# A change to a kernel

A Trainium2 kernel in raw Bass. Each change is traced through the code before it is run; then its result is given, and at the end why.

## The inputs

From the reference program:

~~~python
kernel_name = 'mk_cond_resid_d2_seqx_r8_5d1e61'
~~~

The reference program's inputs, by name, type and shape:

~~~text
x: float32 [32, 32, 512]
itok_Bx16_0_63: int32 [32, 16]
itok_B_207_1644: int32 [32]
itok_B_0_7: int32 [32]
L0_cond_Wq: float32 [4096, 512]
L0_cond_Wk: float32 [1024, 512]
L0_cond_Wv: float32 [1024, 512]
L0_cond_Wo: float32 [512, 4096]
L0_cond_q_norm_w: float32 [128]
L0_cond_k_norm_w: float32 [128]
L0_cond_k_cache: float32 [64, 32, 8, 128]
L0_cond_v_cache: float32 [64, 32, 8, 128]
L1_cond_W: float32 [512, 512]
L1_cond_Wr: float32 [8, 512]
L1_cond_A: float32 [8, 16, 512]
L1_cond_B: float32 [8, 512, 16]
~~~

## The kernel

This version passes the check below. Parts that the changes do not touch are left out, as marked.

~~~python
from contextlib import ExitStack
import concourse.bass as bass
from concourse import mybir
ALU = mybir.AluOpType
ACT = mybir.ActivationFunctionType
AX = mybir.AxisListType
F32 = mybir.dt.float32
F32R = mybir.dt.float32r
I32 = mybir.dt.int32
BF16 = mybir.dt.bfloat16
P = 128
BATCH, SEQ, HID = 32, 32, 512
D, HQ, HK = 128, 32, 8
PAGES, PSIZE, NPP = 64, 32, 16
L = NPP * PSIZE
REP = HQ // HK
GK = 2
GROUPS = HK // GK
TILES = BATCH * SEQ // P
ROWS = P // SEQ
PAIRS = ROWS * GK
# ... lines 22 to 24 left out
KEYS = L + SEQ
SLOTS = 4
HALVES = 10
PARTS = GROUPS * HALVES + 4
NBLK = 3
GQ = GK * REP
# ... lines 31 to 39 left out
def walk(eng, body):
    def group(g, final):
        body(g, 0, final)
        with eng.Fori(1, TILES - 2) as t:
            body(g, t, final)
        body(g, TILES - 2, final)
        body(g, TILES - 1, final)
    with eng.Fori(0, GROUPS - 1) as g:
        group(g, False)
    group(GROUPS - 1, True)
def program(nc, xT, x, kv, wqkv, wo, block_table, seqlens, lang, qw, kw, inv_freq, w1T, aT, bT, out, y_dram):
# ... lines 51 to 57 stand in the diff
    kT_dram = nc.dram_tensor("kT_pages", (GROUPS * PAGES, D, 2 * GK * PSIZE), F32, kind="Internal").ap()
    kT_bytes = kT_dram.rearrange("q d n -> (q d n)").bitcast(U8)
    page_dram = nc.dram_tensor("page_bytes", (GROUPS * TILES, ROWS * NPP), I32, kind="Internal").ap()
    mask_dram = nc.dram_tensor("mask_rows", (BATCH, KEYS), BF16, kind="Internal").ap()
    ctx = ExitStack()
    with ctx:
        sb = lambda n, s, d=F32: ctx.enter_context(nc.sbuf_tensor(n, s, d))
        pb = lambda n, s: ctx.enter_context(nc.psum_tensor(n, s, F32))
        sem = lambda n: ctx.enter_context(nc.semaphore(n))
        w_hi = sb("w_hi", [P, NBLK, KC, 512], F32R)
        w_lo = sb("w_lo", [P, NBLK, KC, 512], F32R)
# ... lines 69 to 74 left out
        raw = sb("raw", [P, 512])
        rope_u = sb("rope_u", [P, 512])
        rope_v = sb("rope_v", [P, 512])
        squares = sb("squares", [P, 512], BF16)
        sumsq = sb("sumsq", [P, NBLK, REP])
        meansq = sb("meansq", [P, NBLK, REP])
        rstd = sb("rstd", [P, REP])
        q_rot = sb("q_rot", [P, GK, 512])
# ... lines 83 to 85 left out
        qT_hi = sb("qT_hi", [P, GK, ROWS, REP, SEQ], F32R)
        qT_lo = sb("qT_lo", [P, GK, ROWS, REP, SEQ], F32R)
# ... lines 88 to 91 left out
        soft = sb("soft", [P, 2 * KEYS + 2 * (L + P)])
        scores = soft[:, 0:2 * KEYS].rearrange("p (a n) -> p a n", a=2)
        probs = soft[:, 2 * KEYS:].rearrange("p (a n) -> p a n", a=2)
        min_all = sb("min_all", [P, PAIRS])
        den = sb("den", [P, PAIRS])
        rden = sb("rden", [P, PAIRS])
# ... lines 98 to 100 left out
        mask = sb("mask", [P, ROWS, KEYS], BF16)
# ... lines 102 to 108 left out
        minus_half = sb("minus_half", [P, REP])
        eps = sb("eps", [P, REP])
# ... lines 111 to 123 left out
        KT = pb("KT", [P, 512])
        PROJ = pb("PROJ", [P, 512])
        MISC = pb("MISC", [P, 512])
        names = ("pos_in row_in row_ready consts_in lang_in bt_in ident_ready iota_ready setup trig const_ready idx_ready v_zero "
                 "stage0_in stage1_in w1_in w_hi_ready w_lo_ready xT_in x_hi_ready x_ready y_init y_in y_added y_stored "
                 "proj_done raw_ready sq_ready ms_ready pow_ready uv_ready sum_ready rot_ready table_ready "
                 "kT_new_done kT_new_hi_ready kT_new_ready slots_ready q_turned qT_hi_ready qT_ready v_own_ready "
                 "ku_done ku_hi ku_ready ku_stored list_ready list_stored pages_in pages_read mask_made mask_stored mask0_in mask1_in "
                 "s_done min_ready exp_done rden_ready probs_ready "
# ... lines 133 to 135 left out
        sm = {n: sem(n) for n in names}
# ... lines 137 to 149 left out
        h_all = probs[:, :, :].rearrange("p a n -> p (a n)")[:, 0:TILES * (ER + E_)].rearrange("p (t n) -> p t n", t=TILES)
# ... lines 151 to 153 left out
        lg = raw[:, 0:64].rearrange("p (t e) -> p t e", t=TILES)
        lower = raw[:, 64:128].rearrange("p (e f) -> p e f", e=E_)
        rank = raw[:, 128:192].rearrange("p (t e) -> p t e", t=TILES)
        gate = raw[:, 192:256].rearrange("p (t e) -> p t e", t=TILES)
        top = raw[:, 256:264]
        total = raw[:, 264:272]
        expo = raw[:, 272:336].rearrange("p (t e) -> p t e", t=TILES)
        y_rows = y_dram.rearrange("(t p) n -> t p n", p=P)
        def three_pass(out_ps, lhs, rhs, n, first=0, stop_at=None):
            mm = None
            for c in range(first, first + n):
# ... lines 165 to 168 left out
        wide = [SX[:, 0:512], SX[:, 512:1024], PT[:, 0:512], PT[:, 512:1024], O[:, :], KT[:, :]]
# ... lines 170 to 173 left out
        def new_rows(b):
            return slice(L - b * SEQ, L - b * SEQ + P)
        K_NEW = MISC[:, 0:GK * P]
        kn = [stage[:, 0, k, :].rearrange("p (c n) -> p c n", c=2) for k in range(2)]
        def unit_views(ps, dst):
            src = ps.rearrange("p (h q s) -> p h q s", h=GK, q=UNIT_PAGES)
            return src, [dst[:, :, z, :, :].rearrange("p q h s -> p h q s") for z in range(2)]
        def unit_split(u, startup):
# ... lines 182 to 198 stand in the diff
            group(GROUPS - 1, True)
        def fetch_page(eng, b, j, reg):
            at = eng.snap(reg, min_val=0, max_val=(GROUPS * PAGES - 1) * PAGE_BYTES)
            eng.dma_start(kT[:, b, j, :, :, :].rearrange("p z h s -> p (z h s)").bitcast(U8),
                          kT_bytes[bass.ds(at, PAGE_BYTES)].rearrange("(d n) -> d n", d=D)).then_inc(kp_in[b], 16)
# ... lines 204 to 207 left out
        WO_FIRST = 2 * NBLK
# ... lines 209 to 235 left out
        def next_tile(g, t):
            return (g + 1, 0) if isinstance(t, int) and t == TILES - 1 else (g, t + 1)
        def table_parts(t):
            c, s = ((a[:, t, :] if isinstance(t, int) else a[:, bass.ds(t, 1), :].rearrange("p a n -> p (a n)"))
                    for a in (cos, sin))
            for z in range(2):
                for f in range(2):
                    cols = slice(f * 64, (f + 1) * 64)
                    other = slice((1 - f) * 64, (2 - f) * 64)
                    yield table[:, 2 * z, cols], c, norm_w[:, z, cols]
                    yield table[:, 2 * z + 1, cols], s, norm_w[:, z, other]
        block = ctx.enter_context(nc.Block())
        @block.sync
        def _(sp):
# ... lines 250 to 252 left out
            page = [sp.alloc_register(f"page{j}") for j in range(2 * SP_PAGES)]
            for half in range(2):
                sp.sem_inc(sm["stage1_in" if half else "stage0_in"], 16)
            def load_half(g, m):
                src = (wqkv[bass.ds(g * NBLK + m // 2, 1), :, :] if m < WO_FIRST
                       else wo[bass.ds(g * 2 + (m - WO_FIRST) // 2, 1), :, :])
                c = m % 2
                sp.dma_start(stage[:, c, :, :], src.rearrange("a p n -> p (a n)").rearrange("p (c n) -> p c n", c=KC)
                             [:, 2 * c:2 * c + 2, :]).then_inc(sm["stage1_in" if c else "stage0_in"], 16)
            def next_half(g, m):
                sp.wait_ge(sm["w_lo_ready"], g * HALVES + m - 1)
                sp.nop(nofuse=True)
                load_half(g, m)
            def load_l1(m):
                sp.wait_ge(sm["w_lo_ready"], GROUPS * HALVES + m - 1)
# ... lines 268 to 272 left out
            def load_x(i, tn):
                sp.wait_ge(sm["x_ready"], i)
                sp.nop(nofuse=True)
                sp.dma_start(x_raw[:, :, :], xT[bass.ds(tn, 1), :, :].rearrange("a p n -> p (a n)")
                             .rearrange("p (c n) -> p c n", c=KC)).then_inc(sm["xT_in"], 16)
            def load_list(i):
                sp.dma_start(pages[:, :], page_dram[bass.ds(i, 1), :]).then_inc(sm["pages_in"], 16)
            def read_pages(i, half):
                sp.wait_ge(sm["pages_in"], (i + 1) * 16)
                sp.nop(nofuse=True)
                sp.reg_load(page, pages[0:1, half * 2 * NPP:(half + 1) * 2 * NPP]
                            .rearrange("a (b j) -> a b j", b=2)[:, :, 0:SP_PAGES])
            def load_pages(i, b):
                sp.wait_ge(sm["s_done"], (i - 1) * PAIRS + b * GK + GK)
                sp.nop(nofuse=True)
# ... lines 288 to 296 stand in the diff
                             .rearrange("(c p) n -> p c n", p=P)).then_inc(kn_in[k], 16)
            def store_unit(n, g, u, startup):
                sp.wait_ge(sm["ku_ready"], n + 1)
                sp.nop(nofuse=True)
                src = unit_split(u, startup)
                sp.dma_start(kT_dram[bass.ds(g * PAGES + u * UNIT_PAGES, UNIT_PAGES), :, :].rearrange("q d n -> d q n"),
                             src.rearrange("p q z h s -> p q (z h s)").bitcast(F32)).then_inc(sm["ku_stored"], 16)
            def load_mask(i, t, half):
                sp.wait_ge(sm["min_ready"], CREDIT + (i - 1) * PAIRS + half * PAIRS // 2 + PAIRS // 2)
                sp.nop(nofuse=True)
                rows = mask_dram[bass.ds(t * ROWS + 2 * half, 2), :].rearrange("(a b) n -> a (b n)", a=1)
                sp.dma_start(mask[:, 2 * half:2 * half + 2, :].rearrange("p b n -> p (b n)"),
                             rows.to_broadcast([P, 2 * KEYS])).then_inc(sm["mask1_in" if half else "mask0_in"], 16)
            sp.dma_start(pages_i, block_table.to_broadcast([P, BATCH * NPP])).then_inc(sm["bt_in"], 16)
            for c in range(4):
                sp.dma_start(v_rows[:, c, :, :], kv[c * 4 * P:(c + 1) * 4 * P, 0:GK * D].rearrange("(c p) n -> p c n", p=P)
                             ).then_inc(kn0_in[c], 16)
            sp.dma_start(x_raw[:, :, :], xT[0, :, :].rearrange("p (c n) -> p c n", c=KC)).then_inc(sm["xT_in"], 16)
            load_half(0, 0)
            load_half(0, 1)
# ... lines 317 to 333 stand in the diff
                             mask_dram[2 * half:2 * half + 2, :].rearrange("(a b) n -> a (b n)", a=1)
                             .to_broadcast([P, 2 * KEYS])).then_inc(sm["mask1_in" if half else "mask0_in"], 16)
            sp.wait_ge(sm["ku_stored"], 16 * UNITS)
# ... lines 337 to 342 stand in the diff
                    sp.wait_ge(sm["x_ready"], 1)
                    sp.dma_start(x_raw[:, :, :], xT[1, :, :].rearrange("p (c n) -> p c n", c=KC)).then_inc(sm["xT_in"], 16)
# ... lines 345 to 352 stand in the diff
                i = g * TILES + t
                fixed = isinstance(t, int)
                last = final and fixed and t == TILES - 1
# ... lines 356 to 362 stand in the diff
                sp.wait_ge(sm["y_stored"], (i + 1) * 16)
# ... lines 364 to 372 stand in the diff
                if not last:
                    read_pages(i + 1, 0)
                    load_pages(i + 1, 0)
                if fixed and t == 0:
                    next_half(g, WO_FIRST + 2)
                if ending:
                    next_half(g + 1, 5)
                if not last:
                    load_mask(i + 1, tn, 0)
                if fixed and t == 0:
# ... lines 383 to 395 stand in the diff
                    next_half(g + 1, 2)
                if before_last:
                    load_l1(2)
                if not last:
                    load_pages(i + 1, 3)
                    if not (final and fixed and t == TILES - 2):
                        sp.wait_ge(sm["pages_read"], i + 2)
                        sp.nop(nofuse=True)
                        load_list(i + 2)
                    load_mask(i + 1, tn, 1)
                if not final and fixed and t == TILES - 2:
# ... lines 407 to 409 left out
                if fixed and t == TILES - 3:
# ... lines 411 to 413 left out
                    else:
                        sp.wait_ge(sm["ku_stored"], (g + 2) * 16 * UNITS)
                        sp.nop(nofuse=True)
                        next_half(g + 1, 0)
# ... lines 418 to 423 stand in the diff
                    for b in range(ROWS):
                        if b < ROWS - 1:
                            sp.wait_ge(sm["pv_done"], CREDIT + i * PAIRS + b * GK + GK)
                            dst = y_flat[:, 2 * b:2 * b + 2, :]
# ... lines 428 to 435 left out
                sp.nop(nofuse=True)
# ... lines 437 to 445 left out
        def _(pe):
            xs = lambda c: (x_hi[:, c, :], x_lo[:, c, :])
            def proj(i, k, part, wcount):
                first, n = part
                if first == 0:
                    if k == 0:
                        pe.wait_ge(sm["x_ready"], i + 1)
                    pe.wait_ge(sm["raw_ready"], i * NBLK + k)
                if first % 2 == 0:
                    pe.wait_ge(sm["w_lo_ready"], wcount + 2 * k + (first + n - 1) // 2 + 1)
                mm = three_pass(PROJ[:, :], xs, lambda c: (w_hi[:, k, c, :], w_lo[:, k, c, :]), n, first, KC - 1)
                if first + n == KC:
                    mm.then_inc(sm["proj_done"], 1)
            def turn_unit(ps, keys):
                for h in range(GK):
                    for c in range(2):
                        at = (h * 2 + c) * P
                        tr = nc.tensor.transpose(ps[:, at:at + P], keys[:, c, h * D:(h + 1) * D], ident[:, :])
                tr.then_inc(sm["ku_done"], 1)
            def turn_k(i):
                pe.wait_ge(sm["rot_ready"], i * NBLK + 1)
# ... lines 467 to 469 left out
            def turn_q(i, h):
                pe.wait_ge(sm["rot_ready"], i * NBLK + 2 + h)
                if h == 0:
                    pe.wait_ge(sm["kT_new_ready"], i + 1)
                else:
                    pe.wait_ge(sm["raw_ready"], i * NBLK + NBLK)
# ... lines 476 to 481 left out
            def score(i, p):
# ... lines 483 to 495 left out
                mm.then_inc(sm["s_done"], 1)
            def turn_probs(i, p):
                b = p // GK
                pe.wait_ge(sm["probs_ready"], i * PAIRS + p + 1)
# ... lines 500 to 503 left out
            def weigh(i, p):
                b, h = p // GK, p % GK
                pe.wait_ge(sm["pT_ready"], i * PAIRS + p + 1)
                pe.wait_ge(sm["o_ready"], CREDIT + i * PAIRS + p)
# ... lines 508 to 511 left out
                cols = slice(h * D, (h + 1) * D)
# ... lines 513 to 517 left out
            def project_out(i, h, part, wcount):
                first, n = part
                if h == 0 and first == 0:
                    pe.wait_ge(sm["y_added"], CREDIT + i)
                pe.wait_ge(sm["w_lo_ready"], wcount + 2 * h)
                pe.wait_ge(sm["o_ready"], CREDIT + i * PAIRS + PAIRS - GK + h + 1)
# ... lines 524 to 542 left out
            pe.wait_ge(sm["ku_ready"], UNITS)
# ... lines 544 to 546 left out
            def body(g, t, final):
                i = g * TILES + t
                fixed = isinstance(t, int)
                end_of_group = fixed and t == TILES - 1
                last = final and end_of_group
# ... lines 552 to 554 left out
                for p in range(PAIRS):
                    turn_probs(i, p)
                    u = unit_at(t, p)
                    if u is not None and not final:
                        pe.wait_ge(kn_in[u_half(p)], (g * (UNITS // 2) + t) * 16)
                        pe.wait_ge(sm["ku_ready"], UNITS + g * UNITS + u)
# ... lines 561 to 611 left out
            pe.wait_ge(sm["w_lo_ready"], PARTS)
            pe.wait_ge(sm["min_ready"], CREDIT + GROUPS * TILES * PAIRS)
            pe.wait_ge(sm["o_ready"], CREDIT + GROUPS * TILES * PAIRS)
# ... lines 615 to 639 left out
        def _(act):
            act.dma_start(seq_i[:, :], seqlens.to_broadcast([P, BATCH])).then_inc(sm["pos_in"], 16)
            act.dma_start(freq[:, :], inv_freq.to_broadcast([P, D // 2])).then_inc(sm["pos_in"], 16)
            act.dma_start(row_i[:, :], seqlens.rearrange("a b -> b a")).then_inc(sm["row_in"], 16)
            act.dma_start(norm_w[:, 0, :], qw.to_broadcast([P, D])).then_inc(sm["consts_in"], 16)
            act.dma_start(norm_w[:, 1, :], kw.to_broadcast([P, D])).then_inc(sm["consts_in"], 16)
            act.dma_start(lang_i[:, :], lang.to_broadcast([P, BATCH])).then_inc(sm["lang_in"], 16)
            page = [act.alloc_register(f"act_page{j}") for j in range(ROWS * ACT_PAGES)]
            def read_pages(i):
                act.wait_ge(sm["pages_in"], (i + 1) * 16)
                act.nop(nofuse=True)
                act.reg_load(page, pages[0:1, :].rearrange("a (b j) -> a b j", b=ROWS)[:, :, SP_PAGES:NPP])
                act.sem_inc(sm["pages_read"], 1)
            def load_pages(b, first, n):
                for j in range(first, first + n):
                    fetch_page(act, b, SP_PAGES + j, page[b * ACT_PAGES + j])
            def take_unit(n, u, ps, startup):
                act.wait_ge(sm["ku_done"], n + 1)
                if not startup:
                    act.wait_ge(sm["ku_stored"], n * 16)
                    act.nop(nofuse=True)
                src, (hi, lo) = unit_views(ps, unit_split(u, startup))
                nc.scalar.activation(hi, src, ACT.Copy).then_inc(sm["ku_hi"], 1)
# ... lines 663 to 667 left out
            def take_block(i, k):
                act.wait_ge(sm["sq_ready"], i * NBLK + k)
                act.wait_ge(sm["proj_done"], i * NBLK + k + 1)
                act.wait_ge(sm["uv_ready"], i * NBLK + k)
                if k == 0:
                    nc.scalar.activation(raw[:, 0:GK * D], PROJ[:, 0:GK * D], ACT.Copy)
                    act.wait_ge(sm["v_own_ready"], i)
# ... lines 675 to 688 stand in the diff
                act.nop(nofuse=True)
                for b in range(ROWS):
                    rows = slice(b * SEQ, (b + 1) * SEQ)
                    kept = nc.scalar.activation(v_own[rows, b, :], v_next[rows, :], ACT.Copy)
                kept.then_inc(sm["v_own_ready"], 1)
# ... lines 694 to 699 left out
            def fill_slots(i, half):
                act.wait_ge(sm["kT_new_ready"], i + 1)
                if not (isinstance(i, int) and i == 0):
                    act.wait_ge(sm["s_done"], (i - 1) * PAIRS + (half + 1) * (PAIRS // 2))
                bs = slice(2 * half, 2 * half + 2)
                nc.scalar.activation(kT[:, bs, NPP, :, :, :].rearrange("p b z h s -> p b (z h s)"),
                                     k_new[:, bs, :, :, :].rearrange("p b z h s -> p b (z h s)"), ACT.Copy
                                     ).then_inc(sm["slots_ready"], 1)
            def take_qT(i, h):
                act.wait_ge(sm["q_turned"], i * GK + h + 1)
                src = PROJ if h else MISC
                nc.scalar.activation(qT_hi[:, h, :, :, :].rearrange("p b r s -> p r b s"),
                                     src[:, :].rearrange("p (r b s) -> p r b s", r=REP, b=ROWS), ACT.Copy
                                     ).then_inc(sm["qT_hi_ready"], 1)
            def take_pT(i, p):
                act.wait_ge(sm["pT_done"], i * PAIRS + p + 1)
                nc.scalar.activation(pT[:, :], PT[:, 0:L + P], ACT.Copy).then_inc(sm["pT_ready"], 1)
            def take_o_hi(i, p):
                b, h = p // GK, p % GK
                act.wait_ge(sm["pv_done"], CREDIT + i * PAIRS + p + 1)
                if p == 0:
                    act.wait_ge(sm["y_done"], CREDIT + i)
                nc.scalar.activation(oT_hi[:, h * REP:(h + 1) * REP, b * SEQ:(b + 1) * SEQ],
                                     O[:, 0:P].rearrange("p (r s) -> p r s", r=REP), ACT.Copy
                                     ).then_inc(sm["o_hi_ready"], 1)
            def exponent(i, p):
                act.wait_ge(sm["min_ready"], CREDIT + i * PAIRS + p + 1)
                nc.scalar.activation(probs[:, p % 2, 0:KEYS], scores[:, p % 2, :], ACT.Exp, bias=min_all[:, p:p + 1],
                                     scale=-1.0, accum_out=den[:, p:p + 1]).then_inc(sm["exp_done"], 1)
# ... lines 729 to 731 left out
            def round_weights(g, t, p, final):
                for m in range(HALVES):
# ... lines 734 to 739 left out
                    else:
                        act.wait_ge(sm["proj_done"], (g + 1) * TILES * NBLK - NBLK + m // 2 + 1)
                    round_half(group * HALVES, m, half_parts(m)[0], stage[:, m % 2, :, :])
                for m in range(4):
                    if final and (t, p) == L1_HI_AT[m]:
                        act.wait_ge(sm["proj_done"], GROUPS * TILES * NBLK - NBLK + max(m - 1, 0) + 1)
                        round_half(GROUPS * HALVES, m, l1_parts(m)[0], l1_stage(m))
            act.wait_ge(sm["setup"], 1)
            nc.scalar.activation(warm[:, :], half_pi[:, 0:1], ACT.Sin).then_inc(sm["warm"], 1)
            def startup_block(k, in_count, src):
                for half in range(2):
                    c = 2 * half
                    if in_count:
                        act.wait_ge(sm["stage1_in" if half else "stage0_in"], in_count)
                    nc.scalar.activation(w_hi[:, k, c:c + 2, :], src(half), ACT.Copy).then_inc(sm["w_hi_ready"], 1)
            for u in range(UNITS):
                take_unit(u, u, wide[u % 6], True)
            act.wait_ge(sm["xT_in"], 16)
            nc.scalar.activation(x_hi[:, :, :], x_raw[:, :, :], ACT.Copy).then_inc(sm["x_hi_ready"], 1)
            startup_block(0, 32, lambda half: stage[:, half, :, :])
            sines()
            act.wait_ge(sm["w1_in"], 16)
            startup_block(1, 0, lambda half: w1_stage[:, 2 * half:2 * half + 2, :])
# ... lines 763 to 772 stand in the diff
            read_pages(0)
# ... lines 774 to 780 stand in the diff
            act.dma_start(y_dram[:, :], x[:, :]).then_inc(sm["y_init"], 16)
            take_qT(0, 1)
            act.wait_ge(sm["v_zero"], 1)
            keep_v(0)
            exponent(0, 1)
            def body(g, t, final):
# ... lines 787 to 825 stand in the diff
                        keep_v(i + 1)
                        exponent(i + 1, 1)
                    if isinstance(t, int):
                        round_weights(g, t, p, final)
            walk_tiles(act, body)
# ... lines 831 to 848 left out
        def _(dve):
# ... lines 850 to 855 left out
            def rest_half(n, m, lo, hi, src):
                dve.wait_ge(sm["w_hi_ready"], n + m + 1)
                dve.wait_ge(sm["w_lo_ready"], n + m)
                V.tensor_tensor(lo, src, hi.bitcast(F32), ALU.subtract).then_inc(sm["w_lo_ready"], 1)
            def rest_weights(g, t, p, final):
                for m in range(HALVES):
# ... lines 862 to 865 left out
                    rest_half((g if own else g + 1) * HALVES, m, lo, hi, stage[:, m % 2, :, :])
                for m in range(4):
                    if final and (t, p) == L1_LO_AT[m]:
                        hi, lo = l1_parts(m)
                        rest_half(GROUPS * HALVES, m, lo, hi, l1_stage(m))
            def startup_rest(k, src):
                for half in range(2):
                    c = 2 * half
                    rest_half(2 * k, half, w_lo[:, k, c:c + 2, :], w_hi[:, k, c:c + 2, :], src(half))
            def split_x(i):
                dve.wait_ge(sm["xT_in"], (i + 1) * 16)
                if not (isinstance(i, int) and i == 0):
                    dve.wait_ge(sm["proj_done"], i * NBLK)
                    V.tensor_copy(x_hi[:, :, :], x_raw[:, :, :]).then_inc(sm["x_hi_ready"], 1)
                dve.wait_ge(sm["x_hi_ready"], i + 1)
                V.tensor_tensor(x_lo[:, :, :], x_raw[:, :, :], x_hi[:, :, :].bitcast(F32), ALU.subtract
                                ).then_inc(sm["x_ready"], 1)
            def rotate(i, k):
                dve.wait_ge(sm["raw_ready"], i * NBLK + k + 1)
                dve.wait_ge(sm["sum_ready"], i * NBLK + k)
                dve.wait_ge(sm["rot_ready"], i * NBLK + k)
                dve.wait_ge(sm["table_ready"], (i + 1) * 8)
                n, tc = (GK, 2) if k == 0 else (REP, 0)
                w = n * D
                V.tensor_tensor(rope_u[:, 0:w].rearrange("p (r d) -> p r d", d=D), raw[:, 0:w].rearrange("p (r d) -> p r d", d=D),
                                table[:, tc:tc + 1, :].to_broadcast([P, n, D]), ALU.mult)
                r4 = lambda a: a[:, 0:w].rearrange("p (r f d) -> p r f d", r=n, f=2)
                V.scalar_tensor_tensor(r4(rope_v)[:, :, 0, :], r4(raw)[:, :, 1, :], -1.0,
                                       table[:, tc + 1:tc + 2, 0:64].to_broadcast([P, n, 64]), ALU.mult, ALU.mult)
# ... lines 895 to 900 stand in the diff
                V.scalar_tensor_tensor(meansq[:, k, 0:n], sumsq[:, k, 0:n], 1.0 / D, eps[:, 0:n], ALU.mult, ALU.add
                                       ).then_inc(sm["ms_ready"], 1)
            def minimum(i, p):
                n = i * PAIRS + p
                b = p // GK
                dve.wait_ge(sm["s_done"], n + 1)
                if not (isinstance(n, int) and n < 2):
# ... lines 908 to 910 left out
                dve.nop(nofuse=True)
                V.tensor_tensor_reduce(scores[:, p % 2, :], SX[:, SX_AT:SX_AT + KEYS], mask[:, b, :], 1.0, BIG,
                                       ALU.add, ALU.min, min_all[:, p:p + 1]).then_inc(sm["min_ready"], 1)
            def normalise(i, p):
# ... lines 915 to 921 stand in the diff
                src = O[:, 0:P].rearrange("p (r s) -> p r s", r=REP)
                hi = oT_hi[:, h * REP:(h + 1) * REP, b * SEQ:(b + 1) * SEQ]
                lo = oT_lo[:, h * REP:(h + 1) * REP, b * SEQ:(b + 1) * SEQ]
                dve.wait_ge(sm["o_hi_ready"], i * PAIRS + p + 1)
                V.tensor_tensor(lo, src, hi.bitcast(F32), ALU.subtract).then_inc(sm["o_ready"], 1)
            def rest_unit(n, u, ps, startup):
                dve.wait_ge(sm["ku_hi"], n + 1)
                src, (hi, lo) = unit_views(ps, unit_split(u, startup))
                V.tensor_tensor(lo, src, hi.bitcast(F32), ALU.subtract).then_inc(sm["ku_ready"], 1)
# ... lines 931 to 936 left out
            def rest_qT(i, h):
# ... lines 938 to 940 left out
                V.tensor_tensor(turned(qT_lo), src[:, :].rearrange("p (r b s) -> p r b s", r=REP, b=ROWS),
                                turned(qT_hi).bitcast(F32), ALU.subtract).then_inc(sm["qT_ready"], 1)
            def add_y(i, dst):
                dve.wait_ge(sm["y_done"], CREDIT + i + 1)
                dve.wait_ge(sm["y_in"], (i + 1) * 16)
                V.tensor_tensor(dst, y_tile[:, :], MISC[:, :], ALU.add).then_inc(sm["y_added"], 1)
# ... lines 947 to 954 left out
            setup(V.tensor_scalar(pos[:, :], pos[:, :], in_page[:, 0:1], None, ALU.add))
            half_d = D // 2
            ang, turns = (a[:, :].rearrange("p (t n) -> p t n", t=TILES) for a in (rope_u, raw))
            setup(V.tensor_tensor(ang, pos[:, :].rearrange("p (t a) -> p t a", a=1).to_broadcast([P, TILES, half_d]),
                                  freq[:, :].rearrange("p (a n) -> p a n", a=1).to_broadcast([P, TILES, half_d]), ALU.mult))
            setup(V.tensor_scalar(turns, ang, 0.15915494309189535, MAGIC, ALU.mult, ALU.add))
            setup(V.tensor_scalar(turns, turns, -MAGIC, None, ALU.add))
            setup(V.scalar_tensor_tensor(sin[:, :, :], turns, -TWO_PI_1, ang, ALU.mult, ALU.add))
            setup(V.scalar_tensor_tensor(sin[:, :, :], turns, -TWO_PI_2, sin[:, :, :], ALU.mult, ALU.add))
            setup(V.scalar_tensor_tensor(sin[:, :, :], turns, -TWO_PI_3, sin[:, :, :], ALU.mult, ALU.add))
            V.tensor_scalar(sin[:, :, :], sin[:, :, :], -PI_LOW, PI_LOW, ALU.max, ALU.min).then_inc(sm["trig"], 1)
            dve.wait_ge(sm["trig"], 1)
            V.scalar_tensor_tensor(cos[:, :, :], sin[:, :, :], -1.0, sin[:, :, :], ALU.mult, ALU.max
                                   ).then_inc(sm["trig"], 1)
            for u in range(UNITS):
                rest_unit(u, u, wide[u % 6], True)
            split_x(0)
            startup_rest(0, lambda half: stage[:, half, :, :])
            dve.wait_ge(sm["consts_in"], 32)
            setup(V.tensor_scalar(norm_w[:, 0, :], norm_w[:, 0, :], -SCALE, None, ALU.mult))
            dve.wait_ge(sm["const_ready"], 2)
            first_table = table_parts(0)
            for dst, a, w in first_table:
                V.tensor_tensor(dst, a, w, ALU.mult).then_inc(sm["table_ready"], 1)
            startup_rest(1, lambda half: w1_stage[:, 2 * half:2 * half + 2, :])
# ... lines 980 to 984 left out
            def scale_first(k):
                V.tensor_tensor(q_rot[:, k - 1, :].rearrange("p (r d) -> p r d", d=D),
                                rope_u[:, :].rearrange("p (r d) -> p r d", d=D),
                                rstd[:, :].rearrange("p (r a) -> p r a", a=1).to_broadcast([P, REP, D]), ALU.mult
                                ).then_inc(sm["rot_ready"], 1)
            def sum_first(k):
# ... lines 991 to 1008 stand in the diff
            mean_square(0, 2)
            sum_first(2)
            normalise(0, 0)
            dve.wait_ge(sm["sum_ready"], 3)
            dve.wait_ge(sm["pow_ready"], 3)
            scale_first(2)
            split_x(1)
            rest_qT(0, 1)
            minimum(0, 1)
            def body(g, t, final):
                i = g * TILES + t
                fixed = isinstance(t, int)
                last = final and fixed and t == TILES - 1
                for p in range(PAIRS):
                    if p + 1 < PAIRS:
# ... lines 1024 to 1050 stand in the diff
                    if fixed:
                        rest_weights(g, t, p, final)
                add_y(i, y_of(TILES - 1) if last else y_tile[:, :])
            walk_tiles(dve, body)
            for t in range(TILES):
# ... lines 1056 to 1067 left out
            gating(V.tensor_tensor(gate, ex.rearrange("p (a e) -> p a e", a=1).to_broadcast(te),
                                   lang_t[:, :].rearrange("p (t a) -> p t a", a=1).to_broadcast(te), ALU.is_equal))
            gating(V.scalar_tensor_tensor(lg, gate, 5.0, h_all[:, :, ER:ER + E_], ALU.mult, ALU.add))
            gating(V.tensor_tensor(lower, ex.rearrange("p (a f) -> p a f", a=1).to_broadcast([P, E_, E_]),
                                   ex.rearrange("p (e a) -> p e a", a=1).to_broadcast([P, E_, E_]), ALU.is_lt))
            other = lg.rearrange("p t (a f) -> p t a f", a=1).to_broadcast(tee)
            own = lg.rearrange("p t (e a) -> p t e a", a=1).to_broadcast(tee)
            gating(V.tensor_tensor(pair_gt, other, own, ALU.is_gt))
            gating(V.tensor_tensor(pair_eq, other, own, ALU.is_equal))
            gating(V.tensor_tensor(pair_eq, pair_eq, lower.rearrange("p (a e) f -> p a e f", a=1).to_broadcast(tee), ALU.mult))
            gating(V.tensor_tensor(pair_gt, pair_gt, pair_eq, ALU.add))
            gating(V.tensor_reduce(rank, pair_gt, AX.X, ALU.add))
            gating(V.tensor_reduce(top, lg, AX.X, ALU.max))
            gating(V.tensor_tensor(lg, lg, top.rearrange("p (t a) -> p t a", a=1).to_broadcast(te), ALU.subtract))
            assert gs[0] == L1_SUB
            dve.wait_ge(sm["l1_e"], 1)
            gating(V.scalar_tensor_tensor(gate, rank, 1.5, expo, ALU.is_lt, ALU.mult))
            gating(V.tensor_reduce(total, gate, AX.X, ALU.add))
            gating(V.reciprocal(total, total))
            gating(V.tensor_scalar(total, total, 2.0, None, ALU.mult))
            gating(V.tensor_tensor(gate, gate, total.rearrange("p (t a) -> p t a", a=1).to_broadcast(te), ALU.mult))
            for t in range(TILES):
                V.tensor_tensor(gh[:, t, :].rearrange("p (e r) -> p e r", e=E_),
                                h_all[:, t, 0:ER].rearrange("p (e r) -> p e r", e=E_),
                                gate[:, t, :].rearrange("p (e a) -> p e a", a=1).to_broadcast([P, E_, R_]), ALU.mult
# ... lines 1093 to 1099 left out
            for t in range(TILES):
                dve.wait_ge(sm["l1_base"], t + 1)
                V.tensor_tensor(y_of(t), wide[t % 6], y_of(t), ALU.add).then_inc(sm["l1_sum"], 1)
# ... lines 1103 to 1105 left out
        def _(pool):
# ... lines 1107 to 1133 left out
            def make_table(i, tn):
                pool.wait_ge(sm["uv_ready"], i * NBLK)
                for dst, a, w in table_parts(tn):
                    G.tensor_tensor(dst, a, w, ALU.mult).then_inc(sm["table_ready"], 1)
            def make_rstd(i, k):
                n = GK if k == 0 else REP
                pool.wait_ge(sm["ms_ready"], i * NBLK + k + 1)
                G.tensor_tensor(rstd[:, 0:n], meansq[:, k, 0:n], minus_half[:, 0:n], ALU.pow).then_inc(sm["pow_ready"], 1)
            def rotate_sum(i, k):
# ... lines 1143 to 1147 left out
                G.tensor_tensor(rope_u[:, 0:w], rope_u[:, 0:w], rope_v[:, 0:w], ALU.add).then_inc(sm["sum_ready"], 1)
# ... lines 1149 to 1166 left out
            G.memset(mask_row[:, L:KEYS], 0.0).then_inc(sm["row_ready"], 1)
# ... lines 1168 to 1172 left out
            G.tensor_scalar(in_page2[:, :], in_page[:, :], 2.0, 1.0, ALU.mult, ALU.add).then_inc(sm["idx_ready"], 1)
# ... lines 1174 to 1177 left out
            for j in range(PPC):
                q = slice(j * PSIZE, (j + 1) * PSIZE)
                G.tensor_scalar(row_base[q, :], pages_f[q, :].rearrange("p (a j) -> p a j", j=PPC)[:, :, j],
                                float(2 * PSIZE), in_page2[q, 0:1], ALU.mult, ALU.add).then_inc(sm["idx_ready"], 1)
            pool.wait_ge(sm["idx_ready"], 2 + PPC)
            take_indices(0, 0, ROWS, 1)
            pool.wait_ge(sm["ku_done"], UNITS)
# ... lines 1185 to 1194 left out
            def body(g, t, final):
                i = g * TILES + t
                fixed = isinstance(t, int)
                last = final and fixed and t == TILES - 1
                tn = 0 if fixed and t == TILES - 1 else t + 1
                def next_values(b, first=0, n=LC):
                    pool.wait_ge(sm["pv_done"], CREDIT + i * PAIRS + b * GK + GK)
# ... lines 1202 to 1212 left out
                pool.wait_ge(sm["pv_done"], CREDIT + i * PAIRS)
# ... lines 1214 to 1270 left out
~~~

## The check

Each version is built for the chip and then run in the instruction-level simulator with its race detector on. The run must end, and the outputs must be finite and agree with the reference within bounds. A version can fail by a data race, a semaphore race, a deadlock, NaN or inf, wrong values, a read of memory that it has not written, or a refusal by the build. The simulator fills memory that was never written with NaN and refuses most reads of bytes that still belong to an earlier tile.

## Change 1, to the kernel above

~~~diff
--- before.py
+++ after.py
@@ -51,7 +51,7 @@
     UNITS = 8
     UNIT_PAGES = PAGES // UNITS
     UNIT_TILES = range(1, 1 + UNITS // 2)
-    SP_PAGES = 12
+    SP_PAGES = 13
     ACT_PAGES = NPP - SP_PAGES
     PAGE_BYTES = D * 2 * GK * PSIZE * 4
     U8 = mybir.dt.uint8
@@ -182,17 +182,18 @@
             w = (wo_hi if u < 4 else wo_lo)[:, 2 * (u % 4):2 * (u % 4) + 2, :] if startup else stage[:, 1, :, :].bitcast(F32R)
             return w.rearrange("p a n -> p (a n)").rearrange("p (q z h s) -> p q z h s", q=UNIT_PAGES, z=2, h=GK)
         UNIT_AT = (2, 6)
+        t_turns = lambda t: not isinstance(t, int) or t in UNIT_TILES
         def unit_at(t, p):
-            if isinstance(t, int) or p not in UNIT_AT:
+            if isinstance(t, int) and t not in UNIT_TILES or p not in UNIT_AT:
                 return None
             return 2 * t - 2 + UNIT_AT.index(p)
         u_half = UNIT_AT.index
         def walk_tiles(eng, body):
             def group(g, final):
                 body(g, 0, final)
-                with eng.Fori(1, 1 + UNITS // 2) as t:
+                with eng.Fori(1, UNITS // 2) as t:
                     body(g, t, final)
-                for t in range(1 + UNITS // 2, TILES):
+                for t in range(UNITS // 2, TILES):
                     body(g, t, final)
             with eng.Fori(0, GROUPS - 1) as g:
                 group(g, False)
@@ -288,9 +289,6 @@
                 for j in range(SP_PAGES):
                     fetch_page(sp, b, j, page[b % 2 * SP_PAGES + j])
             def load_kn(n, g, u, k):
-                if k == 0:
-                    sp.wait_ge(sm["w_lo_ready"], g * HALVES)
-                    sp.nop(nofuse=True)
                 sp.wait_ge(sm["ku_done"], n - 1)
                 sp.nop(nofuse=True)
                 sp.dma_start(kn[k], kv[bass.ds(g * TOKENS_CACHED + u * (2 * P), 2 * P), 0:GK * D]
@@ -317,17 +315,19 @@
             sp.dma_start(w1_stage, wqkv[1, :, :].rearrange("p (c n) -> p c n", c=KC)).then_inc(sm["w1_in"], 16)
             sp.wait_ge(sm["mask_made"], 1)
             sp.dma_start(mask_dram[:, :], y_tile.bitcast(BF16)[0:BATCH, 0:KEYS]).then_inc(sm["mask_stored"], 16)
-            for u in range(UNITS):
+            for u in range(4):
                 store_unit(u, 0, u, True)
+            for half in range(2):
+                sp.wait_ge(sm["w_lo_ready"], half + 1)
+                load_half(0, 4 + half)
             sp.wait_ge(sm["list_ready"], GROUPS)
             for half in range(2):
                 sp.dma_start(page_dram[half * 2 * TILES:(half + 1) * 2 * TILES, :].rearrange("(a t) n -> a (t n)", a=1),
                              lists[half]).then_inc(sm["list_stored"], 16)
+            for u in range(4, UNITS):
+                store_unit(u, 0, u, True)
             sp.wait_ge(sm["list_stored"], 32)
             load_list(0)
-            for half in range(2):
-                sp.wait_ge(sm["w_lo_ready"], half + 1)
-                load_half(0, 4 + half)
             sp.wait_ge(sm["mask_stored"], 16)
             for half in range(2):
                 sp.dma_start(mask[:, 2 * half:2 * half + 2, :].rearrange("p b n -> p (b n)"),
@@ -337,6 +337,9 @@
             for b in range(ROWS):
                 if b % 2 == 0:
                     read_pages(0, b // 2)
+                if b == 2:
+                    sp.wait_ge(sm["pages_read"], 1)
+                    load_list(1)
                 for j in range(SP_PAGES):
                     fetch_page(sp, b, j, page[b % 2 * SP_PAGES + j])
                 if b == 0:
@@ -345,8 +348,6 @@
                 if b == 2:
                     next_half(0, 6)
                     next_half(0, 7)
-            sp.wait_ge(sm["pages_read"], 1)
-            load_list(1)
             sp.wait_ge(sm["y_init"], 16)
             sp.wait_ge(sm["trig"], 2 + ROWS)
             def body(g, t, final):
@@ -356,7 +357,7 @@
                 before_last = final and fixed and t == TILES - 2
                 gn, tn = next_tile(g, t)
                 ending = not final and fixed and t == TILES - 1
-                turning = not final and not fixed
+                turning = not final and t_turns(t)
                 n_unit = UNITS + g * UNITS
                 if not (final and fixed and t >= TILES - 2):
                     load_x(i + 2, (t + 2) % TILES if fixed else t + 2)
@@ -364,9 +365,6 @@
                 sp.nop(nofuse=True)
                 sp.dma_start(y_tile[:, :], y_rows[bass.ds(t, 1), :, :].rearrange("a p n -> p (a n)")
                              ).then_inc(sm["y_in"], 16)
-                if turning:
-                    for k in range(2):
-                        load_kn(n_unit + 2 * t - 2 + k, g + 1, 2 * t - 2 + k, k)
                 if ending:
                     sp.wait_ge(sm["ku_stored"], (g + 2) * 16 * UNITS)
                     sp.nop(nofuse=True)
@@ -383,13 +381,15 @@
                     next_half(g, WO_FIRST + 3)
                 if not last:
                     load_pages(i + 1, 1)
-                if turning:
-                    store_unit(n_unit + 2 * t - 2, g + 1, 2 * t - 2, False)
                 if ending:
                     next_half(g + 1, WO_FIRST)
                 if not last:
                     read_pages(i + 1, 1)
                     load_pages(i + 1, 2)
+                if turning:
+                    store_unit(n_unit + 2 * t - 2, g + 1, 2 * t - 2, False)
+                    if not fixed:
+                        load_kn(n_unit + 2 * t, g + 1, 2 * t, 0)
                 if ending:
                     next_half(g + 1, WO_FIRST + 1)
                 if not final and fixed and t == TILES - 2:
@@ -418,6 +418,13 @@
                         next_half(g + 1, 1)
                 if turning:
                     store_unit(n_unit + 2 * t - 1, g + 1, 2 * t - 1, False)
+                    if not fixed:
+                        load_kn(n_unit + 2 * t + 1, g + 1, 2 * t + 1, 1)
+                if not final and fixed and t == 0:
+                    sp.wait_ge(sm["w_lo_ready"], (g + 1) * HALVES)
+                    sp.nop(nofuse=True)
+                    for k in range(2):
+                        load_kn(n_unit + k, g + 1, k, k)
                 if not final and fixed and t == TILES - 2:
                     next_half(g + 1, 4)
                 if last:
@@ -675,14 +682,6 @@
                     nc.scalar.activation(v_next[:, :], PROJ[:, GK * D:512], ACT.Copy).then_inc(sm["raw_ready"], 1)
                 else:
                     nc.scalar.activation(raw[:, :], PROJ[:, :], ACT.Copy).then_inc(sm["raw_ready"], 1)
-            def square_block(i, k):
-                act.wait_ge(sm["raw_ready"], i * NBLK + k + 1)
-                act.wait_ge(sm["ms_ready"], i * NBLK + k)
-                n = GK if k == 0 else REP
-                for r in range(n):
-                    sq = nc.scalar.activation(squares[:, r * D:(r + 1) * D], raw[:, r * D:(r + 1) * D], ACT.Square,
-                                              accum_out=sumsq[:, k, r:r + 1])
-                sq.then_inc(sm["sq_ready"], 1)
             def keep_v(i):
                 act.wait_ge(sm["raw_ready"], i * NBLK + 1)
                 act.wait_ge(sm["pv_done"], CREDIT + i * PAIRS)
@@ -763,10 +762,8 @@
             act.wait_ge(sm["warm"], 1)
             nc.scalar.activation(warm[:, :], half_pi[:, 0:1], ACT.Exp).then_inc(sm["warm"], 1)
             take_block(0, 0)
-            square_block(0, 0)
             startup_block(2, 48, lambda half: stage[:, half, :, :])
             take_block(0, 1)
-            square_block(0, 1)
             take_kT_new(0)
             fill_slots(0, 0)
             act.wait_ge(sm["ku_stored"], 16 * UNITS)
@@ -774,7 +771,6 @@
             load_pages(0, 0, ACT_PAGES)
             take_qT(0, 0)
             take_block(0, 2)
-            square_block(0, 2)
             for b in range(1, ROWS):
                 load_pages(b, 0, ACT_PAGES)
             exponent(0, 0)
@@ -787,39 +783,44 @@
                 i = g * TILES + t
                 last = final and isinstance(t, int) and t == TILES - 1
                 ending = isinstance(t, int) and t == TILES - 1
+                FETCH_AT = {0: (0, 0, 2), 1: (0, 2, 1), 2: (1, 0, 2), 3: (1, 2, 1), 4: (2, 0, 3), 7: (3, 0, 3)}
                 def next_pages(p):
                     if p == 0:
                         if ending:
                             act.wait_ge(sm["ku_stored"], (g + 2) * 16 * UNITS)
                             act.nop(nofuse=True)
                         read_pages(i + 1)
-                    if p % GK == 0:
-                        act.wait_ge(sm["s_done"], i * PAIRS + p + GK)
+                    b, first, n = FETCH_AT[p]
+                    if first == 0:
+                        act.wait_ge(sm["s_done"], i * PAIRS + b * GK + GK)
                         act.nop(nofuse=True)
-                    load_pages(p // GK, p % GK * (ACT_PAGES // GK), ACT_PAGES // GK)
+                    load_pages(b, first, n)
                 for p in range(PAIRS):
                     take_pT(i, p)
-                    if not last:
+                    if p == UNIT_AT[1] + 1 and unit_at(t, UNIT_AT[1]) is not None and not final:
+                        u = unit_at(t, UNIT_AT[1])
+                        take_unit(UNITS + g * UNITS + u, u, KT[:, :], False)
+                    if not last and p in FETCH_AT:
                         next_pages(p)
-                    if not last and p in (1, 3, 6):
-                        square_block(i + 1, (1, 3, 6).index(p))
                     if not last and p == 3:
                         take_kT_new(i + 1)
                     if not last and p == 5:
+                        fill_slots(i + 1, 0)
                         take_qT(i + 1, 0)
+                    if p == 6:
+                        take_o_hi(i, p)
                     if p + 2 < PAIRS:
                         exponent(i, p + 2)
                     elif p + 2 == PAIRS and not last:
                         exponent(i + 1, 0)
                     if p == 1:
                         fill_slots(i, 1)
-                    if not last and p == 5:
-                        fill_slots(i + 1, 0)
                     if not last and p in (0, 2, 4):
                         take_block(i + 1, (0, 2, 4).index(p))
-                    take_o_hi(i, p)
-                    u = unit_at(t, p)
-                    if u is not None and not final:
+                    if p != 6:
+                        take_o_hi(i, p)
+                    if p == UNIT_AT[0] + 1 and unit_at(t, UNIT_AT[0]) is not None and not final:
+                        u = unit_at(t, UNIT_AT[0])
                         take_unit(UNITS + g * UNITS + u, u, KT[:, :], False)
                     if not last and p == PAIRS - 1:
                         take_qT(i + 1, 1)
@@ -895,6 +896,14 @@
                 V.tensor_tensor(r4(rope_v)[:, :, 1, :], r4(raw)[:, :, 0, :],
                                 table[:, tc + 1:tc + 2, 64:128].to_broadcast([P, n, 64]), ALU.mult
                                 ).then_inc(sm["uv_ready"], 1)
+            def square_block(i, k):
+                dve.wait_ge(sm["raw_ready"], i * NBLK + k + 1)
+                n = GK if k == 0 else REP
+                for r in range(n):
+                    cols = slice(r * D, (r + 1) * D)
+                    sq = V.tensor_tensor_reduce(squares[:, cols], raw[:, cols], raw[:, cols], 1.0, 0.0, ALU.mult, ALU.add,
+                                                sumsq[:, k, r:r + 1])
+                sq.then_inc(sm["sq_ready"], 1)
             def mean_square(i, k):
                 n = GK if k == 0 else REP
                 dve.wait_ge(sm["sq_ready"], i * NBLK + k + 1)
@@ -915,7 +924,7 @@
                 dve.wait_ge(sm["exp_done"], CREDIT + i * PAIRS + p + 1)
                 V.reciprocal(rden[:, p:p + 1], den[:, p:p + 1]).then_inc(sm["rden_ready"], 1)
                 dve.wait_ge(sm["rden_ready"], i * PAIRS + p + 1)
-                V.tensor_tensor(probs[:, p % 2, 0:KEYS], probs[:, p % 2, 0:KEYS], rden[:, p:p + 1].to_broadcast([P, KEYS]), ALU.mult
+                V.tensor_scalar(probs[:, p % 2, 0:KEYS], probs[:, p % 2, 0:KEYS], rden[:, p:p + 1], None, ALU.mult
                                 ).then_inc(sm["probs_ready"], 1)
             def take_o(i, p):
                 b, h = p // GK, p % GK
@@ -991,18 +1000,22 @@
                 dve.wait_ge(sm["uv_ready"], k + 1)
                 V.tensor_tensor(rope_u[:, :], rope_u[:, :], rope_v[:, :], ALU.add).then_inc(sm["sum_ready"], 1)
             rotate(0, 0)
+            square_block(0, 0)
             mean_square(0, 0)
             rest_half(4, 0, w_lo[:, 2, 0:2, :], w_hi[:, 2, 0:2, :], stage[:, 0, :, :])
             rotate(0, 1)
+            square_block(0, 1)
             mean_square(0, 1)
             sum_first(1)
             rest_half(4, 1, w_lo[:, 2, 2:4, :], w_hi[:, 2, 2:4, :], stage[:, 1, :, :])
             dve.wait_ge(sm["sum_ready"], 2)
             dve.wait_ge(sm["pow_ready"], 2)
+            dve.wait_ge(sm["list_stored"], 32)
             scale_first(1)
             rest_kT_new(0)
             rest_qT(0, 0)
             rotate(0, 2)
+            square_block(0, 2)
             dve.wait_ge(sm["w_lo_ready"], 4)
             V.memset(probs[:, :, KEYS:L + P], 0.0)
             minimum(0, 0)
@@ -1024,27 +1037,30 @@
                         normalise(i, p + 1)
                     elif not last:
                         normalise(i + 1, 0)
+                    if not last and p == 6:
+                        square_block(i + 1, 2)
+                        mean_square(i + 1, 2)
                     if p + 2 < PAIRS:
                         minimum(i, p + 2)
                     elif p + 2 == PAIRS and not last:
                         minimum(i + 1, 0)
+                    for late, at in ((2, UNIT_AT[0]), (1, UNIT_AT[1])):
+                        if p == at + late and unit_at(t, at) is not None and not final:
+                            u = unit_at(t, at)
+                            rest_unit(UNITS + g * UNITS + u, u, KT[:, :], False)
                     if not last:
                         if p in (1, 2, 4):
                             rotate(i + 1, p // 2)
                         if p == 3:
                             rest_kT_new(i + 1)
                         if p in (1, 3):
+                            square_block(i + 1, p // 2)
                             mean_square(i + 1, p // 2)
                         if p == 5:
                             rest_qT(i + 1, 0)
                     take_o(i, p)
-                    u = unit_at(t, p)
-                    if u is not None and not final:
-                        rest_unit(UNITS + g * UNITS + u, u, KT[:, :], False)
-                    if not last and p == 6:
-                        mean_square(i + 1, 2)
-                        if not (final and fixed and t >= TILES - 2):
-                            split_x(i + 2)
+                    if p == PAIRS - 1 and not (final and fixed and t >= TILES - 2):
+                        split_x(i + 2)
                     if not last and p == PAIRS - 1:
                         rest_qT(i + 1, 1)
                         minimum(i + 1, 1)
~~~

### Trace

1. Hunks in order.
- `SP_PAGES` 12→13, so `ACT_PAGES` 4→3; registers and `kp_in`.
- `unit_at`, `t_turns`, `walk_tiles`: the register loop covers tiles 1..3; tile 4 becomes fixed.
- `load_kn`: the `w_lo_ready` wait is removed.
- SP startup: halves 4 and 5 load earlier; list stores precede units 4..7; `load_list(1)` moves to b==2.
- SP body: `load_kn` runs one tile ahead, stores move; buffers `stage[:,0]`, `stage[:,1]`, sems `kn_in`, `ku_stored`.
- ACT: `square_block` removed; `FETCH_AT`; `take_unit`, `fill_slots` and `take_o_hi` move.
- DVE: `square_block` added on `squares`/`sumsq`; `normalise` uses `tensor_scalar`; `list_stored` wait; `rest_unit` and `split_x` move.

2. Page split. SP fetches j=0..12 and ACT `SP_PAGES + j`, j=0..2, so 13..15: 16 pages, 256 increments on `kp_in[b]`, as 12+4 gave. The SP `reg_load` slice is 2×13=26 values into `page` of `2 * SP_PAGES` = 26 registers. ACT has 4×3=12. SP gains two long-lived registers; the Trainium skill gives no register limit, so a small build risk stays.
`FETCH_AT` covers b0 as 2+1, b1 as 2+1, b2 as 3 at p=4, b3 as 3 at p=7. The wait `i*PAIRS + b*GK + GK` gives 2, 4, 6, 8 beyond i*8, ahead of each slot's first overwrite. `read_pages(i + 1)` reloads the registers at p=0, after the prior p=7 fetch. Closed.

3. Are all units visited once? Loop t=1..3 gives units 0..5 and fixed t=4 gives 2·4−2=6 and 7. Fixed t=0,5,6,7 return None. `load_kn` at t=0 loads 0 and 1; t=1 loads 2,3; t=2 loads 4,5; t=3 loads 6,7; t=4 loads none because of `if not fixed`. Entering tile t, each `kn_in[k]` has g·4+t loads, which is PE's `(g * (UNITS // 2) + t) * 16`. The last fixed tile gives (4g+4)·16. Counts agree.

4. Does a prefetch overwrite live data? `kn[k]` is `stage[:, 0, k]`. The first pair waits `w_lo_ready >= (g+1)*HALVES`, so every half of group g has been split. That count is reachable in tile 0: `rest_weights` runs only for fixed tiles, and the earlier version demanded the same total at tile 1 inside the register loop. Neither this wait nor the tile-0 weight work needs a later SP instruction.
Later loads wait `ku_done >= n-1`. For n=n_unit+2 that means unit n_unit has been transposed, the previous user of kn[0]. ACT's first write of `stage[:,1]` follows PE's `ku_done`, which follows these loads and hence the w_lo wait. At tile 5, half 0 waits for `ku_stored` of all units, which tile 4 issued. Closed.

5. Unit pipeline in tile t, units A (PE p=2) and B (PE p=6). ACT takes A at the end of p=3, DVE splits A at p=4. PE's B waits `ku_ready` for A. ACT takes B at p=7 after `ku_stored >= n*16`, which needs A's store. SP issues that store after `load_pages(i+1,2)`, whose wait is scores through pair 5; nothing there needs ACT p=7. DVE splits B at p=7 after `normalise(i+1,0)`, whose exponent ACT issues at p=6. SP stores B at tile end. The next tile's A waits for that store at ACT p=3, and the store precedes SP's next `load_x`. No cycle. KT passes PE→ACT→DVE→PE through `ku_done`, `ku_hi`, `ku_ready`, so no two engines share the bank unordered, which the Trainium skill's PSUM page requires.

6. Squares on DVE. Trip: ACT p=0 copies raw block 0; DVE p=1 rotates and squares it; ACT p=2 `take_block(i+1,1)` waits `sq_ready` and `uv_ready`, both given. DVE p=2 rotates block 1, p=3 squares it; ACT p=4 copies block 2; DVE p=4 rotates, p=6 squares, giving `sq_ready` for the following tile's block 0. Startup follows the same order: rotate, square, then ACT's next block. The `ms_ready` wait vanished with the ACT function; `mean_square` now precedes the next square of that `sumsq[:,k]` on the same DVE queue, and `normalise`'s `rden_ready` wait, on a DVE instruction issued after that `mean_square`, stands between the two. The read after the write is guarded by `sq_ready` in `mean_square`. The instruction has the argument form of `minimum`, with init 0.0, mult, add. `squares` is bf16 but the accumulator output `sumsq` is fp32, so the running sum is not narrow.

7. `normalise`: `rden[:, p:p+1]` is a [P,1] scalar operand. The Trainium skill's Vector page warns that such a read after a same-engine write is stale without a semaphore; `dve.wait_ge(sm["rden_ready"], ...)` stands between. Input and output are identical in place, not shifted, so a two-port mode does not break it.

8. ACT order. At p=6 `take_o_hi` precedes `exponent(i+1,0)`. It needs `weigh(i,6)`, hence `pT_ready` (already given) and `o_ready` from DVE p=5. `fill_slots(i+1,0)` at p=5 needs `rest_kT_new(i+1)` from DVE p=3 and scores through pair 3. Both close.

9. `split_x(i+2)` now follows `take_o(i,7)`. Could PE need its x_ready before `weigh(i,7)`? The next projection writes PROJ, and `turn_q(i+1,1)` also uses PROJ, read by `rest_qT(i+1,1)`, which DVE issues after `split_x`. A projection of tile i+2 must thus already follow that point. SP's next `load_x` waits for it only after all of SP's tile-i work. Exclusion of final t≥6 matches the loads: closed.

10. Startup. `load_half(0,4+half)` waits `w_lo_ready` 1 and 2, so its stage half is consumed. Formerly these loads followed `list_stored`, indirectly protecting the list source until later work. The new `dve.wait_ge(sm["list_stored"], 32)` before `scale_first(1)` restores that for q_rot and everything behind it. The definition of `lists` is left out, so writes between the loads and that line, such as raw block 1, cannot be checked. Where the lists live decides this.
`load_list(1)` at b==2 follows SP's own `read_pages(0,1)` and ACT's `pages_read`, so both readers are done. ACT reaches `read_pages(0)` after `ku_stored` 128, block 1 and slot filling; SP has issued all their loads, and halves 6 and 7 are not needed there. No hang.

11. Weighing. No printed line yields a fault. The riskiest new access is the prefetch into `stage[:, 0]` at tile 0, closed by `sp.wait_ge(sm["w_lo_ready"], (g + 1) * HALVES)`. Remaining doubts are the hidden placement of `lists` (a race if unprotected) and SP's two extra registers. The forecast is a pass.

Verdict before the run: it passes the check (chance of passing: 81 in 100).

### Result

The version passed the check. It also gave the right result on a Trainium2 chip.

## Why change 1 passed

A near version failed with a data race:

~~~text
RaceCondition: Single-core race (core 0)
WRITE(q_rot) without proper synchronization with prior op READ(q_rot) that updates list_stored to 16, but this WRITE only waited on list_stored >= 0. The prior op is SDMA packets on HWDGE queue of SP (qSPDynamicHW) engines 0 (#16 on engine 0).
Prior Instruction I-89 :  SP DMACopy wait:S[list_ready]>=4 out=[dt.int32@page_bytes_set:[[1024, 1], [1, 1024]]] in=[dt.int32@q_rot_set:[[1024, 1], [1, 1024]]] queue=qSPDynamicHW mode=Copy oob_is_err=True cce_op=AluOpType.bypass single_packet=False ant_dge_precooked=True  update:S[list_stored]+=16
[cut]
~~~

From that version to this one:

~~~diff
--- before.py
+++ after.py
@@ -1011,4 +1011,5 @@
             dve.wait_ge(sm["sum_ready"], 2)
             dve.wait_ge(sm["pow_ready"], 2)
+            dve.wait_ge(sm["list_stored"], 32)
             scale_first(1)
             rest_kT_new(0)
~~~

The easiest place to break was the startup move of `load_half(0, 4 + half)` ahead of the list stores. Before the change, SP passed `sp.wait_ge(sm["list_stored"], 32)` before loading halves 4 and 5. ACT rounded block 2 only at stage count 48, and DVE's `rest_half(4, 0, ...)` waited for that rounding. So `scale_first(1)`, which writes `q_rot`, came after the stores had finished reading their source.

The move cuts that chain. The near version's message shows I-89 reading `q_rot` into `page_bytes`, and a write of `q_rot` that had waited only for `list_stored >= 0`. The message does not name the writing instruction. It is likely `scale_first(1)`, since the only differing line stands directly before it. `dve.wait_ge(sm["list_stored"], 32)` covers both stores, 16 each, and every later DVE write.

The rule comes from the message and from the DMA page: only the full completion count shows that a DMA is finished.

The prefetch into `kn` is held by `w_lo_ready >= (g + 1) * HALVES` for the first pair and by `ku_done >= n - 1` for later ones. Squaring keeps its `sq_ready` count before `mean_square`. The simulator and the chip both gave the right result.

The trace in hindsight. The forecast was right. Step 10 decided it: it saw that the moved loads had protected the list source and that the new `list_stored` wait replaces them. Step 10 rested on the left-out definition of `lists`. The message places the source of I-89, one of the two list stores, in `q_rot`, and the pass settles the doubt about earlier writes such as raw block 1 for this checker. Step 9 leaned on left-out lines of `rest_qT` and of PE's body for the order of a later projection. The build settles step 2's doubt about two more SP registers. The named second doubt, the registers, is no fault in the passing version.

To carry over. When startup loads move ahead of a DMA completion wait, find which buffer that DMA reads and check that its next writer on another engine still waits for the full count, here 32 for two stores.
